# A change to a kernel

A Trainium2 kernel in raw Bass. Each change is traced through the code before it is run; then its result is given, and at the end why.

## The inputs

From the reference program:

~~~python
kernel_name = 'mk_dlrm_tower_d1_rec_r8_5c25bf'
~~~

The reference program's inputs, by name, type and shape:

~~~text
dense_ctx: float32 [1024, 16]
ids: int32 [1024, 39]
tbl_0: float32 [12500, 16]
tbl_1: float32 [1250, 16]
tbl_2: float32 [1000, 16]
tbl_3: float32 [12500, 16]
tbl_4: float32 [12500, 16]
tbl_5: float32 [12500, 16]
tbl_6: float32 [125000, 16]
tbl_7: float32 [125000, 16]
tbl_8: float32 [125000, 16]
tbl_9: float32 [125000, 16]
tbl_10: float32 [1250, 16]
tbl_11: float32 [125000, 16]
tbl_12: float32 [1000, 16]
tbl_13: float32 [1000, 16]
tbl_14: float32 [125000, 16]
tbl_15: float32 [1000, 16]
tbl_16: float32 [1250, 16]
tbl_17: float32 [125000, 16]
tbl_18: float32 [12500, 16]
tbl_19: float32 [12500, 16]
tbl_20: float32 [1000, 16]
tbl_21: float32 [1000, 16]
tbl_22: float32 [125000, 16]
tbl_23: float32 [1250, 16]
tbl_24: float32 [1000, 16]
tbl_25: float32 [1250, 16]
tbl_26: float32 [1250, 16]
tbl_27: float32 [125000, 16]
tbl_28: float32 [12500, 16]
tbl_29: float32 [1250, 16]
tbl_30: float32 [125000, 16]
tbl_31: float32 [1000, 16]
tbl_32: float32 [12500, 16]
tbl_33: float32 [1000, 16]
tbl_34: float32 [1000, 16]
tbl_35: float32 [12500, 16]
tbl_36: float32 [125000, 16]
tbl_37: float32 [1250, 16]
tbl_38: float32 [1250, 16]
W_top1: float32 [400, 512]
b_top1: float32 [512]
W_top2: float32 [512, 256]
b_top2: float32 [256]
W_top3: float32 [256, 1]
L0_rec_f0: float32 [1521, 128]
L0_rec_f1: float32 [4992, 128]
L0_rec_f2: float32 [4992, 128]
~~~

## The kernel

This version passes the check below.

~~~python
from contextlib import ExitStack
import numpy as np
import concourse.bass as bass
from concourse import mybir
F32 = mybir.dt.float32
F32R = mybir.dt.float32r
U32 = mybir.dt.uint32
ALU = mybir.AluOpType
ACT = mybir.ActivationFunctionType
AX_X = mybir.AxisListType.X
P = 128
B, F, D, G = 1024, 39, 16, 128
H1, H2 = 512, 256
DENSE = 16
TB = P // D
TILES = 4
GCOLS = TILES * P
BATCH = P
GROUPS = BATCH * D // GCOLS
STEPS = GROUPS * TILES
NBATCH = B // BATCH
NGROUP = GROUPS * NBATCH
SHIFTS = F // 2 + 1
SPT = P // F
KT = -(-SHIFTS // SPT)
KR = SPT * F
FX = F + 1
SHIFTED = 16 * (SHIFTS + SPT)
FB = 4
BANKS = -(-F // FB)
RING = 5
ACT_BANKS = (0, 3, 5, 8)
NA = len(ACT_BANKS)
DVE_BANKS = tuple(q for q in range(BANKS) if q not in ACT_BANKS)
MACS = sum(min(FB, F - FB * q) for q in DVE_BANKS)
CHAINS = 2
TERMS = NA * FB
W1_CHUNKS = 3
S3_BANK, X1_BANK, MISC_BANK = 5, 6, 7
SPLIT = (0, 1, 2, 3)
NS = len(SPLIT)
CIN1_ORDER = (0, 1, 4, 5, 6, 2, 3)
PRODUCTS = ((0, 1), (0, 4), (0, 7), (1, 1), (1, 4), (1, 7), (2, 1))
SCALARS = (1, 0)
S3_AT = 5
HIGHS = ((0, 6), (0, 9), (1, 2), (1, 5))
POOL_LOWS = {0: (0, 1), 1: (2, 3)}
CIN1 = ((1, 6), (1, 9), (2, 2), (2, 5), (2, 8), (3, 1), (3, 3))
STORE_X1, SPLIT_X1 = (3, 4), (3, 5)
CIN3 = (7, 8, 9)
L1_BANKS = ((6, 0, 1, 2), (3, 4, 0, 1))
L2_BANKS = ((6, 2), (3, 4))
L3_BANKS = (5, 2)
ROWS_AT = (9, 3)
TURNS = ((9, 7), (10, 0), (10, 4), (10, 8))
TREE = (8, 4, 2)
def layout_constants():
    mask = (np.arange(P)[:, None] // D == np.arange(TB)[None, :]).astype(np.float32)
    return mask, np.eye(P, dtype=np.float32)
def rows_of(k):
    return min(SPT, SHIFTS - SPT * k) * F
def pair_rows():
    s = np.arange(SHIFTS)[:, None]
    f = np.arange(F)[None, :]
    g = (f + s) % F
    return (f * F + g).reshape(-1), (g * F + f)[1:].reshape(-1)
def cin_tower(nc, dense_ctx, ids, tables, w_top1, b_top1, w_top2, b_top2, w_top3,
              w0_pair, w0_mirror, f1, f2, c_mask, c_eye, out):
    with ExitStack() as ctx:
        def sb(name, shape, dt=F32):
            return ctx.enter_context(nc.sbuf_tensor(name, shape, dt))
        def sem(name):
            return ctx.enter_context(nc.semaphore(name))
        w1_high = sb("w1_high", [P, F * G], F32R)
        w1_low = sb("w1_low", [P, F * G], F32R)
        w2 = sb("w2", [P, F, G])
        w0 = sb("w0", [KR, KT, G])
        w0_high = sb("w0_high", [KR, NS, G], F32R)
        w0_low = sb("w0_low", [KR, NS, G], F32R)
        mask = sb("mask", [P, TB])
        eye = sb("eye", [P, P])
        ids_now = sb("ids_now", [P, F], U32)
        x0_in = sb("x0_in", [P, F, D])
        x0_rows = sb("x0_rows", [P, 2, F * D])
        x0_cols = sb("x0_cols", [2 * F, BATCH * D])
        x0_copy = sb("x0_copy", [KR, GCOLS])
        prods = sb("prods", [P, KT, GCOLS])
        prods_high = sb("prods_high", [KR, NS, GCOLS], F32R)
        prods_low = sb("prods_low", [KR, NS, GCOLS], F32R)
        x1_high = sb("x1_high", [P, 2, GCOLS], F32R)
        x1_low = sb("x1_low", [P, 2, GCOLS], F32R)
        x0_scal = sb("x0_scal", [P, 2, TILES, FX])
        x0_diag = sb("x0_diag", [P, 2, TB, FX])
        terms = sb("terms", [P, 2, TERMS, G])
        x2 = sb("x2", [P, 2, G])
        s3 = sb("s3", [P, FX, BATCH])
        r1 = sb("r1", [P, B])
        r2 = sb("r2", [P, B])
        r3 = sb("r3", [P, B])
        wt1 = sb("wt1", [P, 3, H1])
        wt1_dense = sb("wt1_dense", [DENSE, H1])
        wt2 = sb("wt2", [P, H1 // P, H2])
        wt3 = sb("wt3", [P, H2 // P])
        bt1 = sb("bt1", [P, H1 // P])
        bt2 = sb("bt2", [P, H2 // P])
        dense_rows = sb("dense_rows", [P, NBATCH, DENSE])
        dense_t = sb("dense_t", [DENSE, B])
        w1_raw = s3[:, :, :].rearrange("p f b -> p (f b)")[:, 0:F * G]
        terms_flat = terms[:, :, :, :].rearrange("p a t g -> p (a t g)")
        w0_a, w0_b = (terms_flat[0:KR, i * KT * G:(i + 1) * KT * G] for i in range(2))
        h1 = terms_flat[:, 0:2 * H1 // P * 512].rearrange("p (h c n) -> p h c n", h=2, c=H1 // P)
        h2 = prods[:, 0:2 * H2 // P, :].rearrange("p (h c) n -> p h c n", h=2)
        y_row = x0_cols[0:1, 0:B]
        ps = ctx.enter_context(nc.psum_tensor("ps", [P, 8, 512], F32))
        s_ids = sem("ids_loaded")
        s_const = sem("constants_loaded")
        s_w1 = [sem(f"w1_loaded{c}") for c in range(W1_CHUNKS)]
        s_w0 = sem("w0_loaded")
        s_w2 = sem("w2_loaded")
        s_top = sem("mlp_weights_loaded")
        s_gather = sem("rows_gathered")
        s_ones = sem("ones_set")
        s_w1h = sem("w1_high_ready")
        s_w1l = sem("w1_low_ready")
        s_w0s = sem("w0_folded")
        s_w0h = sem("w0_high_ready")
        s_w0l = sem("w0_low_ready")
        s_rows = sem("rows_put_aside")
        s_turn = sem("x0_transposed")
        s_cols = sem("x0_cols_stored")
        s_shift = sem("shifted_rows_loaded")
        s_prod = sem("products_ready")
        s_high = sem("product_highs_ready")
        s_low1 = sem("product_lows_ready")
        s_x1 = sem("x1_summed")
        s_x1h = sem("x1_high_ready")
        s_x1l = sem("x1_low_ready")
        s_r1 = sem("r1_ready")
        s_st = sem("scalars_turned")
        s_scal = sem("scalars_stored")
        s_y = sem("y_bank_ready")
        s_ya = sem("y_bank_scaled")
        s_mac = sem("macs_done")
        s_tree = sem("partial_adds")
        s_x2 = sem("x2_ready")
        s_diag = sem("x0_diag_ready")
        s_s3 = sem("s3_summed")
        s_s3e = sem("s3_stored")
        s_l3 = sem("r3_summed")
        s_r = sem("r2_r3_stored")
        s_den = sem("dense_turned")
        s_dene = sem("dense_stored")
        s_h1 = sem("h1_summed")
        s_h1e = sem("h1_stored")
        s_h2 = sem("h2_summed")
        s_h2e = sem("h2_stored")
        s_out = sem("y_summed")
        s_oute = sem("y_stored")
        s_done = sem("output_written")
        CREDIT_A, CREDIT_MAC, CREDIT_X2, CREDIT_S3, CREDIT_S3E, CREDIT_R = NA, MACS, 2, 2, 1, 1
        def banks_before(kind, n):
            t, q = divmod(n, BANKS)
            return t * len(kind) + sum(1 for k in kind if k < q)
        def macs_before(n):
            t, q = divmod(n, BANKS)
            return t * MACS + sum(min(FB, F - FB * k) for k in DVE_BANKS if k < q)
        def prologue_then_batches(eng, step, prologue, tail):
            prologue()
            for u in range(2):
                step(0, u, False)
            with eng.Fori(0, NBATCH - 1) as bt:
                for u in range(2, STEPS + 2):
                    step(bt, u, False)
            for u in range(2, STEPS):
                step(NBATCH - 1, u, True)
            tail(NBATCH - 1)
        block = ctx.enter_context(nc.Block())
        @block.sync
        def _(sp):
            sp.dma_start(ids_now[:, :], ids[0:BATCH, :].bitcast(U32)).then_inc(s_ids, 16)
            sp.dma_start(w0_a.rearrange("r (k m) -> r k m", m=G), w0_pair.rearrange("k r m -> r k m")).then_inc(s_w0, 16)
            sp.dma_start(w0_b.rearrange("r (k m) -> r k m", m=G), w0_mirror.rearrange("k r m -> r k m")).then_inc(s_w0, 16)
            f1_v = f1.rearrange("(f g) m -> g f m", g=G)
            n = F // W1_CHUNKS
            for c in range(W1_CHUNKS):
                sp.dma_start(w1_raw[:, c * n * G:(c + 1) * n * G].rearrange("p (f m) -> p f m", m=G),
                             f1_v[:, c * n:(c + 1) * n, :]).then_inc(s_w1[c], 16)
            sp.dma_start(w2[:, :, :], f2.rearrange("(f g) m -> g f m", g=G)).then_inc(s_w2, 16)
            def load_ids(bt):
                sp.wait_ge(s_gather, bt * (16 * F))
                sp.dma_start(ids_now[:, :], ids[bass.ds(bt * BATCH, BATCH), :].bitcast(U32)) \
                    .then_inc(s_ids, 16)
            def shift(gf, j):
                if j > 0:
                    sp.wait_ge(s_x1, gf)
                at = j % GROUPS * GCOLS
                for i in range(SPT):
                    sp.dma_start(x0_copy[i * F:(i + 1) * F, :], x0_cols[0:F, at:at + GCOLS]) \
                        .then_inc(s_shift, 16)
                for n in range(SHIFTS):
                    k, i = divmod(n, SPT)
                    sp.dma_start(prods[i * F:(i + 1) * F, k, :], x0_cols[n:n + F, at:at + GCOLS]) \
                        .then_inc(s_shift, 16)
            load_ids(1)
            sp.wait_ge(s_cols, 1)
            shift(0, 0)
            with sp.Fori(0, NBATCH - 2) as bt:
                for j in range(1, GROUPS):
                    shift(bt * GROUPS + j, j)
                load_ids(bt + 2)
                shift(bt * GROUPS + GROUPS, GROUPS)
            for gf in range((NBATCH - 2) * GROUPS + 1, NGROUP):
                shift(gf, gf % GROUPS or GROUPS)
            for h in range(2):
                sp.wait_ge(s_oute, h + 1)
                sp.dma_start(out.rearrange("b o -> o b")[:, h * 512:(h + 1) * 512],
                             y_row[:, h * 512:(h + 1) * 512]).then_inc(s_done, 16)
            sp.wait_ge(s_done, 32)
        @block.gpsimd
        def _(pool):
            pool.sem_inc(s_x2, CREDIT_X2)
            def gather(f):
                pool.indirect_dma_start(
                    out=x0_in[:, f, :], out_offset=None, in_=tables[f],
                    in_offset=bass.IndirectOffsetOnAxis(ap=ids_now[:, f:f + 1], axis=0),
                ).then_inc(s_gather, 16)
            def split_low(gf, i):
                pool.wait_ge(s_high, gf * NS + i + 1)
                nc.gpsimd.tensor_tensor(prods_low[:, i, :], prods[0:KR, SPLIT[i], :],
                                        prods_high[:, i, :].bitcast(F32), ALU.subtract).then_inc(s_low1, 1)
            def prologue():
                pool.wait_ge(s_ids, 16)
                for f in range(F):
                    gather(f)
                for i in range(NS):
                    split_low(0, i)
            def add_up(bt, u, front=True):
                gf = bt * GROUPS + u // TILES + 1
                if front:
                    for i in POOL_LOWS.get(u % TILES, ()):
                        split_low(gf, i)
                t = terms[:, u % 2]
                pool.wait_ge(s_ya, bt * (STEPS * NA) + NA * (u + 1) + CREDIT_A)
                pool.wait_ge(s_mac, bt * (STEPS * MACS) + MACS * (u + 1) + CREDIT_MAC)
                for i, n in enumerate(TREE):
                    if i:
                        pool.wait_ge(s_tree, bt * (STEPS * len(TREE)) + len(TREE) * u + i)
                    nc.gpsimd.tensor_tensor(t[:, 0:n], t[:, 0:n], t[:, n:2 * n], ALU.add).then_inc(s_tree, 1)
                pool.wait_ge(s_tree, bt * (STEPS * len(TREE)) + len(TREE) * (u + 1))
                pool.wait_ge(s_s3, bt * STEPS + u - 1 + CREDIT_S3)
                nc.gpsimd.tensor_tensor(x2[:, u % 2], t[:, 0], t[:, 1], ALU.add).then_inc(s_x2, 1)
            def share(done, n, steps):
                left = F - done
                return range(done + left * n // steps, done + left * (n + 1) // steps)
            prologue()
            pool.wait_ge(s_ids, 2 * 16)
            pool.wait_ge(s_rows, 1)
            wanted, ahead = ROWS_AT[0], 12
            for f in range(ahead):
                gather(f)
            for u in range(wanted):
                if u < wanted - 1:
                    for f in share(ahead, u, wanted - 1):
                        gather(f)
                add_up(0, u)
            with pool.Fori(0, NBATCH - 2) as bt:
                pool.wait_ge(s_ids, (bt + 3) * 16)
                pool.wait_ge(s_rows, bt + 2)
                add_up(bt, wanted)
                for n in range(STEPS - 1):
                    for f in share(0, n, STEPS - 1):
                        gather(f)
                    add_up(bt, wanted + 1 + n)
            for u in range(wanted, 2 * STEPS):
                add_up(NBATCH - 2, u, u < 2 * STEPS - TILES)
        @block.tensor
        def _(pe):
            pe.sem_inc(s_s3, CREDIT_S3)
            def may_turn(bt, r):
                if r == 0:
                    pe.wait_ge(s_rows, bt + 2)
                    pe.wait_ge(s_scal, bt * GROUPS + GROUPS)
                else:
                    pe.wait_ge(s_cols, (bt + 1) * 4 + r)
            def turn(r, bank):
                rows = x0_rows[:, :, :].rearrange("p t (f d) -> p (t f) d", d=D)
                for i in range(4):
                    mm = nc.tensor.transpose(ps[0:2 * F, bank, i * P:(i + 1) * P],
                                             rows[:, :, 4 * r + i], eye[:, :])
                mm.then_inc(s_turn, 1)
            def turn_scalars(gf, j):
                pe.wait_ge(s_const, 16 * 2)
                pe.wait_ge(s_scal, gf)
                if j == GROUPS:
                    pe.wait_ge(s_cols, gf + 4)
                for t in range(TILES):
                    at = (j % GROUPS * TILES + t) * P
                    mm = nc.tensor.transpose(ps[:, MISC_BANK, t * F:(t + 1) * F],
                                             x0_cols[0:F, at:at + P], eye[0:F, 0:F])
                mm.then_inc(s_st, 1)
            def cin1(gf, k, first=False, cols=None):
                if k == CIN1_ORDER[0] and not first:
                    pe.wait_ge(s_r1, gf)
                rows = rows_of(k)
                if k in SPLIT:
                    i = SPLIT.index(k)
                    pe.wait_ge(s_low1, gf * NS + i + 1)
                    passes = ((w0_high[:, i, :], prods_high[:, i, :]), (w0_low[:, i, :], prods_high[:, i, :]),
                              (w0_high[:, i, :], prods_low[:, i, :]))
                else:
                    pe.wait_ge(s_prod, gf * KT + k + 1)
                    passes = ((w0[0:rows, k, :], prods[0:rows, k, :]),)
                if cols is not None:
                    pe.wait_ge(s_cols, cols)
                for n, (w, x) in enumerate(passes):
                    mm = nc.tensor.matmul(ps[:, X1_BANK, :], w, x, start=(k == CIN1_ORDER[0] and n == 0),
                                          stop=(k == CIN1_ORDER[-1] and n == len(passes) - 1))
                if k == CIN1_ORDER[-1]:
                    mm.then_inc(s_x1, 1)
            def cin2(bt, u, q, turn_next):
                n = BANKS * u + q
                old = n - RING
                if old % BANKS in ACT_BANKS:
                    pe.wait_ge(s_ya, bt * (STEPS * NA) + banks_before(ACT_BANKS, old + 1) + CREDIT_A)
                else:
                    pe.wait_ge(s_mac, bt * (STEPS * MACS) + macs_before(old + 1) + CREDIT_MAC)
                if u % TILES == 0 and q == 0:
                    pe.wait_ge(s_x1h, bt * GROUPS + u // TILES + 1)
                    pe.wait_ge(s_x1l, bt * GROUPS + u // TILES + 1)
                par, at = u // TILES % 2, u % TILES * P
                width = min(FB, F - FB * q) * G
                y = ps[:, n % RING, 0:width]
                high = w1_high[:, q * FB * G:q * FB * G + width]
                low = w1_low[:, q * FB * G:q * FB * G + width]
                nc.tensor.matmul(y, x1_high[:, par, at:at + P], high, start=True, stop=False)
                nc.tensor.matmul(y, x1_high[:, par, at:at + P], low, start=False, stop=False)
                if turn_next:
                    may_turn(bt, TURNS.index((u, q)))
                nc.tensor.matmul(y, x1_low[:, par, at:at + P], high, start=False, stop=True) \
                    .then_inc(s_y, 1)
            def sum_s3(bt, u):
                pe.wait_ge(s_x2, bt * STEPS + u - 1 + CREDIT_X2)
                pe.wait_ge(s_diag, bt * STEPS + u - 1)
                pe.wait_ge(s_s3e, bt * STEPS + u - 2 + CREDIT_S3E)
                nc.tensor.matmul(ps[:, S3_BANK, 0:TB * FX], x2[:, u % 2, :],
                                 x0_diag[:, u % 2].rearrange("p b f -> p (b f)"),
                                 start=True, stop=True).then_inc(s_s3, 1)
            def cin3(bt, lo, hi, scalars=NGROUP):
                if lo == 0:
                    pe.wait_ge(s_s3e, bt * STEPS + STEPS + CREDIT_S3E)
                    pe.wait_ge(s_scal, scalars)
                for f in range(lo, hi):
                    mm = nc.tensor.matmul(ps[:, MISC_BANK, 0:BATCH], w2[:, f, :], s3[:, f, :],
                                          start=(f == 0), stop=(f == F - 1))
                if hi == F:
                    mm.then_inc(s_l3, 1)
            def prologue():
                pe.wait_ge(s_const, 16 * 2)
                pe.wait_ge(s_top, 16 * 7)
                for c in range(NBATCH // 4):
                    for i in range(4):
                        mm = nc.tensor.transpose(ps[0:DENSE, c, i * P:(i + 1) * P],
                                                 dense_rows[:, 4 * c + i, :], eye[:, :])
                    mm.then_inc(s_den, 1)
                pe.wait_ge(s_dene, NBATCH // 4)
                pe.wait_ge(s_rows, 1)
                for r in range(4):
                    turn(r, r)
                pe.wait_ge(s_cols, 1)
                turn_scalars(0, 0)
                pe.wait_ge(s_w0s, 1)
                pe.wait_ge(s_w0h, NS)
                pe.wait_ge(s_w0l, NS)
                for k in CIN1_ORDER:
                    cin1(0, k, True)
                pe.wait_ge(s_w1h, W1_CHUNKS)
                pe.wait_ge(s_w1l, W1_CHUNKS)
                pe.wait_ge(s_cols, 4)
                pe.wait_ge(s_w2, 16)
            def step(bt, u, last):
                tile, j = u % TILES, u // TILES + 1
                front = not (last and j == GROUPS)
                gf = bt * GROUPS + j
                for q in range(BANKS):
                    turns = not last and (u, q) in TURNS
                    if (tile, q) == SCALARS and j == 2:
                        pe.wait_ge(s_r, bt * 2 + CREDIT_R)
                    cin2(bt, u, q, turns)
                    if q == S3_AT and u >= 2:
                        sum_s3(bt, u)
                    if turns:
                        turn(TURNS.index((u, q)), MISC_BANK)
                    if front and (tile, q) == SCALARS:
                        turn_scalars(gf, j)
                    if front and (tile, q) in CIN1:
                        n = CIN1.index((tile, q))
                        cin1(gf, CIN1_ORDER[n], False, bt * 4 + 8 if n == KT - 1 and j == GROUPS - 1 and not last else None)
                    if u == STEPS + 1 and q in CIN3:
                        part = CIN3.index(q)
                        cin3(bt, F * part // len(CIN3), F * (part + 1) // len(CIN3), gf + 1)
            def layer1(h):
                cols = slice(h * 512, (h + 1) * 512)
                terms1 = [(wt1_dense, dense_t)] + [(wt1[:, k, :], x) for k, x in enumerate((r1, r2, r3))]
                for c, bank in enumerate(L1_BANKS[h]):
                    if h == 0 and bank < RING:
                        pe.wait_ge(s_ya, NBATCH * STEPS * NA + CREDIT_A)
                        pe.wait_ge(s_mac, NBATCH * STEPS * MACS + CREDIT_MAC)
                    for k, (w, x) in enumerate(terms1):
                        mm = nc.tensor.matmul(ps[:, bank, :], w[:, c * P:(c + 1) * P], x[:, cols],
                                              start=(k == 0), stop=(k == len(terms1) - 1))
                    mm.then_inc(s_h1, 1)
            def layer2(h):
                for c, bank in enumerate(L2_BANKS[h]):
                    for k in range(H1 // P):
                        if c == 0:
                            pe.wait_ge(s_h1e, 4 * h + k + 1)
                        mm = nc.tensor.matmul(ps[:, bank, :], wt2[:, k, c * P:(c + 1) * P],
                                              h1[:, h, k, :], start=(k == 0), stop=(k == H1 // P - 1))
                    mm.then_inc(s_h2, 1)
            def layer3(h):
                for k in range(H2 // P):
                    pe.wait_ge(s_h2e, 2 * h + k + 1)
                    mm = nc.tensor.matmul(ps[0:1, L3_BANKS[h], :], wt3[:, k:k + 1], h2[:, h, k, :],
                                          start=(k == 0), stop=(k == H2 // P - 1))
                mm.then_inc(s_out, 1)
            def tail(bt):
                sum_s3(bt, STEPS)
                pe.wait_ge(s_r1, NGROUP)
                layer1(0)
                sum_s3(bt, STEPS + 1)
                layer2(0)
                cin3(bt, 0, F)
                layer3(0)
                pe.wait_ge(s_r, 2 * NBATCH + CREDIT_R)
                layer1(1)
                layer2(1)
                layer3(1)
            prologue_then_batches(pe, step, prologue, tail)
        @block.scalar
        def _(act):
            act.dma_start(eye[:, :], c_eye[:, :]).then_inc(s_const, 16)
            act.dma_start(mask[:, :], c_mask[:, :]).then_inc(s_const, 16)
            act.dma_start(wt1[:, :, :], w_top1[0:3 * P, :].rearrange("(k p) n -> p k n", p=P)) \
                .then_inc(s_top, 16)
            act.dma_start(wt1_dense[:, :], w_top1[3 * P:3 * P + DENSE, :]).then_inc(s_top, 16)
            act.dma_start(wt2[:, :, :], w_top2.rearrange("(k p) n -> p k n", p=P)).then_inc(s_top, 16)
            act.dma_start(wt3[:, :], w_top3[:, :]).then_inc(s_top, 16)
            act.dma_start(bt1[:, :], b_top1[:, :]).then_inc(s_top, 16)
            act.dma_start(bt2[:, :], b_top2[:, :]).then_inc(s_top, 16)
            act.dma_start(dense_rows[:, :, :], dense_ctx.rearrange("(c p) k -> p c k", p=P)) \
                .then_inc(s_top, 16)
            act.sem_inc(s_ya, CREDIT_A)
            act.sem_inc(s_s3e, CREDIT_S3E)
            act.sem_inc(s_r, CREDIT_R)
            def put_aside(bt):
                act.wait_ge(s_gather, (bt + 1) * (16 * F))
                nc.scalar.activation(
                    x0_rows[:, :, :],
                    x0_in[:, :, :].rearrange("p f d -> p (f d)").unsqueeze(1).to_broadcast([P, 2, F * D]),
                    ACT.Copy).then_inc(s_rows, 1)
            def store_cols(bt, r):
                if r == 0:
                    act.wait_ge(s_shift, bt * (GROUPS * SHIFTED))
                act.wait_ge(s_turn, bt * 4 + r + 1)
                nc.scalar.activation(
                    x0_cols[:, :].rearrange("k (b d) -> k d b", d=D)[:, 4 * r:4 * r + 4, :],
                    ps[0:2 * F, MISC_BANK, :].rearrange("k (d b) -> k d b", d=4), ACT.Copy).then_inc(s_cols, 1)
            def store_first_cols(samples, n):
                act.wait_ge(s_turn, 4)
                nc.scalar.activation(
                    x0_cols[:, :].rearrange("k (b d) -> k d b", d=D)[:, :, samples],
                    ps[0:2 * F, 0:4, :].rearrange("k r (d b) -> k (r d) b", d=4)[:, :, samples],
                    ACT.Copy).then_inc(s_cols, n)
            def store_scalars(gf, j, guard):
                act.wait_ge(s_st, gf + 1)
                if guard:
                    act.wait_ge(s_diag, (gf - 1) * TILES)
                nc.scalar.activation(x0_scal[:, j % 2, :, 0:F],
                                     ps[:, MISC_BANK, 0:TILES * F].rearrange("p (t f) -> p t f", f=F),
                                     ACT.Copy).then_inc(s_scal, 1)
            def split_high(gf, i):
                act.wait_ge(s_prod, gf * KT + SPLIT[i] + 1)
                nc.scalar.activation(prods_high[:, i, :], prods[0:KR, SPLIT[i], :], ACT.Copy).then_inc(s_high, 1)
            def store_x1(gf, j):
                act.wait_ge(s_x1, gf + 1)
                nc.scalar.activation(x1_high[:, j % 2, :], ps[:, X1_BANK, :], ACT.Copy).then_inc(s_x1h, 1)
            def scale(bt, u, q):
                if q == ACT_BANKS[0]:
                    act.wait_ge(s_x2, bt * STEPS + u - 1 + CREDIT_X2)
                    if u % TILES == 0:
                        act.wait_ge(s_scal, bt * GROUPS + u // TILES + 1)
                act.wait_ge(s_y, bt * (STEPS * BANKS) + BANKS * u + q + 1)
                for i in range(FB):
                    f = FB * q + i
                    op = nc.scalar.activation(
                        terms[:, u % 2, FB * ACT_BANKS.index(q) + i, :],
                        ps[:, (BANKS * u + q) % RING, i * G:(i + 1) * G], ACT.Copy,
                        scale=x0_scal[:, u // TILES % 2, u % TILES, f:f + 1])
                op.then_inc(s_ya, 1)
            def store_s3(bt, u):
                if u == 2:
                    act.wait_ge(s_r, bt * 2 + CREDIT_R)
                act.wait_ge(s_s3, bt * STEPS + u - 1 + CREDIT_S3)
                at = (u - 2) * TB
                nc.scalar.activation(s3[:, :, at:at + TB],
                                     ps[:, S3_BANK, 0:TB * FX].rearrange("p (b f) -> p f b", f=FX),
                                     ACT.Copy).then_inc(s_s3e, 1)
            def store_r(bt):
                act.wait_ge(s_s3e, bt * STEPS + STEPS + CREDIT_S3E)
                nc.scalar.activation(r2[:, bass.ds(bt * BATCH, BATCH)], s3[:, F, :], ACT.Copy).then_inc(s_r, 1)
                act.wait_ge(s_l3, bt + 1)
                nc.scalar.activation(r3[:, bass.ds(bt * BATCH, BATCH)], ps[:, MISC_BANK, 0:BATCH],
                                     ACT.Copy).then_inc(s_r, 1)
            def prologue():
                act.wait_ge(s_w0s, 1)
                for i, k in enumerate(SPLIT):
                    nc.scalar.activation(w0_high[:, i, :], w0[:, k, :], ACT.Copy).then_inc(s_w0h, 1)
                n = F // W1_CHUNKS * G
                for c in range(W1_CHUNKS):
                    act.wait_ge(s_w1[c], 16)
                    nc.scalar.activation(w1_high[:, c * n:(c + 1) * n], w1_raw[:, c * n:(c + 1) * n],
                                         ACT.Copy).then_inc(s_w1h, 1)
                for c in range(NBATCH // 4):
                    act.wait_ge(s_den, c + 1)
                    nc.scalar.activation(dense_t[:, c * 512:(c + 1) * 512], ps[0:DENSE, c, :],
                                         ACT.Copy).then_inc(s_dene, 1)
                put_aside(0)
                store_first_cols(slice(0, GCOLS // D), 1)
                act.wait_ge(s_ones, 1)
                store_scalars(0, 0, False)
                store_first_cols(slice(GCOLS // D, BATCH), 3)
                for i in range(NS):
                    split_high(0, i)
                store_x1(0, 0)
            def step(bt, u, last):
                tile, j = u % TILES, u // TILES + 1
                front = not (last and j == GROUPS)
                gf = bt * GROUPS + j
                for q in range(BANKS):
                    if q in ACT_BANKS:
                        scale(bt, u, q)
                    if q == S3_AT + 1 and u >= 2:
                        store_s3(bt, u)
                    if not last and (u, q) == ROWS_AT:
                        put_aside(bt + 1)
                    if not last and (u, q) in TURNS:
                        store_cols(bt + 1, TURNS.index((u, q)))
                    if front and (tile, q) == SCALARS:
                        store_scalars(gf, j, True)
                    if front and (tile, q) in HIGHS:
                        split_high(gf, HIGHS.index((tile, q)))
                    if front and (tile, q) == STORE_X1:
                        store_x1(gf, j)
                if u == STEPS + 1:
                    store_r(bt)
            def store_h1(h):
                for c, bank in enumerate(L1_BANKS[h]):
                    act.wait_ge(s_h1, 4 * h + c + 1)
                    nc.scalar.activation(h1[:, h, c, :], ps[:, bank, :], ACT.Relu,
                                         bias=bt1[:, c:c + 1]).then_inc(s_h1e, 1)
            def store_h2(h):
                for c, bank in enumerate(L2_BANKS[h]):
                    act.wait_ge(s_h2, 2 * h + c + 1)
                    nc.scalar.activation(h2[:, h, c, :], ps[:, bank, :], ACT.Relu,
                                         bias=bt2[:, c:c + 1]).then_inc(s_h2e, 1)
            def store_y(h):
                act.wait_ge(s_out, h + 1)
                nc.scalar.activation(y_row[:, h * 512:(h + 1) * 512], ps[0:1, L3_BANKS[h], :],
                                     ACT.Copy).then_inc(s_oute, 1)
            def tail(bt):
                store_s3(bt, STEPS)
                store_h1(0)
                store_s3(bt, STEPS + 1)
                store_h2(0)
                store_r(bt)
                store_y(0)
                store_h1(1)
                store_h2(1)
                store_y(1)
            prologue_then_batches(act, step, prologue, tail)
        @block.vector
        def _(dve):
            dve.sem_inc(s_mac, CREDIT_MAC)
            def multiply(gf, k):
                if k == 0:
                    dve.wait_ge(s_shift, gf * SHIFTED + SHIFTED)
                rows = rows_of(k)
                nc.vector.tensor_tensor(prods[0:rows, k, :], prods[0:rows, k, :], x0_copy[0:rows, :],
                                        ALU.mult).then_inc(s_prod, 1)
            def split_x1(gf, j):
                dve.wait_ge(s_x1h, gf + 1)
                nc.vector.tensor_tensor(x1_low[:, j % 2, :], ps[:, X1_BANK, :],
                                        x1_high[:, j % 2, :].bitcast(F32), ALU.subtract).then_inc(s_x1l, 1)
                nc.vector.tensor_reduce(r1[:, bass.ds(gf * (GCOLS // D), GCOLS // D)],
                                        ps[:, X1_BANK, :].rearrange("p (b d) -> p b d", d=D),
                                        AX_X, ALU.add).then_inc(s_r1, 1)
            def mac(bt, u, q):
                if q == DVE_BANKS[0]:
                    dve.wait_ge(s_ya, bt * (STEPS * NA) + NA * u + 1 + CREDIT_A)
                    if u % TILES == 0:
                        dve.wait_ge(s_scal, bt * GROUPS + u // TILES + 1)
                dve.wait_ge(s_y, bt * (STEPS * BANKS) + BANKS * u + q + 1)
                done = macs_before(q)
                for i in range(min(FB, F - FB * q)):
                    f, n = FB * q + i, done + i
                    acc = terms[:, u % 2, n % CHAINS, :]
                    y = ps[:, (BANKS * u + q) % RING, i * G:(i + 1) * G]
                    x0 = x0_scal[:, u // TILES % 2, u % TILES, f:f + 1]
                    if n >= CHAINS:
                        dve.wait_ge(s_mac, bt * (STEPS * MACS) + MACS * u + n - CHAINS + 1 + CREDIT_MAC)
                    nc.vector.scalar_tensor_tensor(out=acc, in0=y, scalar=x0, in1=acc, op0=ALU.mult,
                                                   op1=ALU.add).then_inc(s_mac, 1)
            def diagonal(bt, u):
                dve.wait_ge(s_s3, bt * STEPS + u - 2 + CREDIT_S3)
                t = u - 1
                nc.vector.tensor_tensor(
                    x0_diag[:, t % 2],
                    x0_scal[:, t // TILES % 2, t % TILES, :].unsqueeze(1).to_broadcast([P, TB, FX]),
                    mask[:, :].unsqueeze(2).to_broadcast([P, TB, FX]), ALU.mult).then_inc(s_diag, 1)
            def prologue():
                nc.vector.memset(x0_scal[:, :, :, :], 1.0).then_inc(s_ones, 1)
                dve.wait_ge(s_w0, 32)
                nc.vector.tensor_tensor(w0[:, :, :].rearrange("r k m -> r (k m)"), w0_a, w0_b, ALU.add) \
                    .then_inc(s_w0s, 1)
                dve.wait_ge(s_w0h, NS)
                for i, k in enumerate(SPLIT):
                    nc.vector.tensor_tensor(w0_low[:, i, :], w0[:, k, :], w0_high[:, i, :].bitcast(F32),
                                            ALU.subtract).then_inc(s_w0l, 1)
                n = F // W1_CHUNKS * G
                for c in range(W1_CHUNKS):
                    dve.wait_ge(s_w1h, c + 1)
                    nc.vector.tensor_tensor(w1_low[:, c * n:(c + 1) * n], w1_raw[:, c * n:(c + 1) * n],
                                            w1_high[:, c * n:(c + 1) * n].bitcast(F32), ALU.subtract) \
                        .then_inc(s_w1l, 1)
                for k in range(KT):
                    multiply(0, k)
                split_x1(0, 0)
            def step(bt, u, last):
                tile, j = u % TILES, u // TILES + 1
                front = not (last and j == GROUPS)
                gf = bt * GROUPS + j
                for q in range(BANKS):
                    if q in DVE_BANKS:
                        mac(bt, u, q)
                    if q == 2 and u >= 1:
                        diagonal(bt, u)
                    if front and (tile, q) in PRODUCTS:
                        multiply(gf, PRODUCTS.index((tile, q)))
                    if front and (tile, q) == SPLIT_X1:
                        split_x1(gf, j)
            prologue_then_batches(dve, step, prologue, lambda bt: diagonal(bt, STEPS))
TOP = ("W_top1", "b_top1", "W_top2", "b_top2", "W_top3")
def kernel(**inputs):
    import concourse.bacc as bacc
    from concourse.bass_utils import run_bass_kernel_spmd
    rows, mirror = pair_rows()
    f0 = np.asarray(inputs["L0_rec_f0"])
    w0_pair = np.zeros((KT * KR, G), f0.dtype)
    w0_pair[:SHIFTS * F] = f0[rows]
    w0_mirror = np.zeros((KT * KR, G), f0.dtype)
    w0_mirror[F:SHIFTS * F] = f0[mirror]
    c_mask, c_eye = layout_constants()
    named = {"dense_ctx": inputs["dense_ctx"], "ids": inputs["ids"]}
    named |= {f"tbl_{f}": inputs[f"tbl_{f}"] for f in range(F)}
    named |= {name: inputs[name] for name in TOP}
    for name in ("b_top1", "b_top2", "W_top3"):
        named[name] = np.asarray(inputs[name]).reshape(-1, P).T
    named |= {"w0_pair": w0_pair.reshape(KT, KR, G), "w0_mirror": w0_mirror.reshape(KT, KR, G),
              "f1": inputs["L0_rec_f1"], "f2": inputs["L0_rec_f2"],
              "c_mask": c_mask, "c_eye": c_eye}
    nc = bacc.Bacc("TRN2", target_bir_lowering=False, num_devices=1)
    arrays, ap = {}, {}
    for name, x in named.items():
        a = np.ascontiguousarray(x)
        arrays["in_" + name] = a
        ap[name] = nc.dram_tensor("in_" + name, a.shape, mybir.dt.from_np(a.dtype), kind="ExternalInput").ap()
    out = nc.dram_tensor("out_y", (B, 1), F32, kind="ExternalOutput").ap()
    cin_tower(nc, ap["dense_ctx"], ap["ids"], [ap[f"tbl_{f}"] for f in range(F)],
              *[ap[name] for name in TOP], ap["w0_pair"], ap["w0_mirror"], ap["f1"], ap["f2"],
              ap["c_mask"], ap["c_eye"], out)
    r = run_bass_kernel_spmd(nc, [arrays], core_ids=[0])
    return r.results[0]["out_y"]
~~~

## The check

Each version is built for the chip and then run in the instruction-level simulator with its race detector on. The run must end, and the outputs must be finite and agree with the reference within bounds. A version can fail by a data race, a semaphore race, a deadlock, NaN or inf, wrong values, a read of memory that it has not written, or a refusal by the build. The simulator fills memory that was never written with NaN and refuses most reads of bytes that still belong to an earlier tile.

## Change 1, to the kernel above

~~~diff
--- before.py
+++ after.py
@@ -25,7 +25,8 @@
 KT = -(-SHIFTS // SPT)
 KR = SPT * F
 FX = F + 1
-SHIFTED = 16 * (SHIFTS + SPT)
+CYCLIC = KR + KT - 1
+MOVED = 16 * (KT - 1)
 FB = 4
 BANKS = -(-F // FB)
 RING = 5
@@ -57,13 +58,11 @@
 def layout_constants():
     mask = (np.arange(P)[:, None] // D == np.arange(TB)[None, :]).astype(np.float32)
     return mask, np.eye(P, dtype=np.float32)
-def rows_of(k):
-    return min(SPT, SHIFTS - SPT * k) * F
 def pair_rows():
-    s = np.arange(SHIFTS)[:, None]
-    f = np.arange(F)[None, :]
-    g = (f + s) % F
-    return (f * F + g).reshape(-1), (g * F + f)[1:].reshape(-1)
+    k, i, f = np.ogrid[:KT, :SPT, :F]
+    g, h = (f - KT * i) % F, (f + k) % F
+    apart = KT * i + k + 0 * f
+    return g * F + h, h * F + g, apart
 def cin_tower(nc, dense_ctx, ids, tables, w_top1, b_top1, w_top2, b_top2, w_top3,
               w0_pair, w0_mirror, f1, f2, c_mask, c_eye, out):
     with ExitStack() as ctx:
@@ -81,9 +80,9 @@
         eye = sb("eye", [P, P])
         ids_now = sb("ids_now", [P, F], U32)
         x0_in = sb("x0_in", [P, F, D])
-        x0_rows = sb("x0_rows", [P, 2, F * D])
-        x0_cols = sb("x0_cols", [2 * F, BATCH * D])
-        x0_copy = sb("x0_copy", [KR, GCOLS])
+        x0_rows = sb("x0_rows", [P, CYCLIC * D])
+        x0_cols = sb("x0_cols", [CYCLIC, BATCH * D])
+        x0_first = sb("x0_first", [KR, 2, GCOLS])
         prods = sb("prods", [P, KT, GCOLS])
         prods_high = sb("prods_high", [KR, NS, GCOLS], F32R)
         prods_low = sb("prods_low", [KR, NS, GCOLS], F32R)
@@ -128,7 +127,8 @@
         s_rows = sem("rows_put_aside")
         s_turn = sem("x0_transposed")
         s_cols = sem("x0_cols_stored")
-        s_shift = sem("shifted_rows_loaded")
+        s_first = sem("first_factor_moved")
+        s_moved = sem("second_factors_moved")
         s_prod = sem("products_ready")
         s_high = sem("product_highs_ready")
         s_low1 = sem("product_lows_ready")
@@ -190,27 +190,32 @@
                 sp.wait_ge(s_gather, bt * (16 * F))
                 sp.dma_start(ids_now[:, :], ids[bass.ds(bt * BATCH, BATCH), :].bitcast(U32)) \
                     .then_inc(s_ids, 16)
-            def shift(gf, j):
+            def move_first(j):
+                at = j % GROUPS * GCOLS
+                for i in range(SPT):
+                    row = -KT * i % F
+                    sp.dma_start(x0_first[i * F:(i + 1) * F, j % 2, :], x0_cols[row:row + F, at:at + GCOLS]) \
+                        .then_inc(s_first, 16)
+            def move(gf, j):
                 if j > 0:
                     sp.wait_ge(s_x1, gf)
+                if j % GROUPS == 0:
+                    move_first(j)
                 at = j % GROUPS * GCOLS
-                for i in range(SPT):
-                    sp.dma_start(x0_copy[i * F:(i + 1) * F, :], x0_cols[0:F, at:at + GCOLS]) \
-                        .then_inc(s_shift, 16)
-                for n in range(SHIFTS):
-                    k, i = divmod(n, SPT)
-                    sp.dma_start(prods[i * F:(i + 1) * F, k, :], x0_cols[n:n + F, at:at + GCOLS]) \
-                        .then_inc(s_shift, 16)
+                for k in range(1, KT):
+                    sp.dma_start(prods[0:KR, k, :], x0_cols[k:k + KR, at:at + GCOLS]).then_inc(s_moved, 16)
+                if j % GROUPS < GROUPS - 1:
+                    move_first(j + 1)
             load_ids(1)
-            sp.wait_ge(s_cols, 1)
-            shift(0, 0)
+            sp.wait_ge(s_cols, 4)
+            move(0, 0)
             with sp.Fori(0, NBATCH - 2) as bt:
                 for j in range(1, GROUPS):
-                    shift(bt * GROUPS + j, j)
+                    move(bt * GROUPS + j, j)
                 load_ids(bt + 2)
-                shift(bt * GROUPS + GROUPS, GROUPS)
+                move(bt * GROUPS + GROUPS, GROUPS)
             for gf in range((NBATCH - 2) * GROUPS + 1, NGROUP):
-                shift(gf, gf % GROUPS or GROUPS)
+                move(gf, gf % GROUPS or GROUPS)
             for h in range(2):
                 sp.wait_ge(s_oute, h + 1)
                 sp.dma_start(out.rearrange("b o -> o b")[:, h * 512:(h + 1) * 512],
@@ -254,7 +259,7 @@
                 return range(done + left * n // steps, done + left * (n + 1) // steps)
             prologue()
             pool.wait_ge(s_ids, 2 * 16)
-            pool.wait_ge(s_rows, 1)
+            pool.wait_ge(s_rows, 2)
             wanted, ahead = ROWS_AT[0], 12
             for f in range(ahead):
                 gather(f)
@@ -265,7 +270,7 @@
                 add_up(0, u)
             with pool.Fori(0, NBATCH - 2) as bt:
                 pool.wait_ge(s_ids, (bt + 3) * 16)
-                pool.wait_ge(s_rows, bt + 2)
+                pool.wait_ge(s_rows, bt * 2 + 4)
                 add_up(bt, wanted)
                 for n in range(STEPS - 1):
                     for f in share(0, n, STEPS - 1):
@@ -278,14 +283,14 @@
             pe.sem_inc(s_s3, CREDIT_S3)
             def may_turn(bt, r):
                 if r == 0:
-                    pe.wait_ge(s_rows, bt + 2)
+                    pe.wait_ge(s_rows, bt * 2 + 4)
                     pe.wait_ge(s_scal, bt * GROUPS + GROUPS)
                 else:
                     pe.wait_ge(s_cols, (bt + 1) * 4 + r)
             def turn(r, bank):
-                rows = x0_rows[:, :, :].rearrange("p t (f d) -> p (t f) d", d=D)
+                rows = x0_rows[:, :].rearrange("p (f d) -> p f d", d=D)
                 for i in range(4):
-                    mm = nc.tensor.transpose(ps[0:2 * F, bank, i * P:(i + 1) * P],
+                    mm = nc.tensor.transpose(ps[0:CYCLIC, bank, i * P:(i + 1) * P],
                                              rows[:, :, 4 * r + i], eye[:, :])
                 mm.then_inc(s_turn, 1)
             def turn_scalars(gf, j):
@@ -301,7 +306,6 @@
             def cin1(gf, k, first=False, cols=None):
                 if k == CIN1_ORDER[0] and not first:
                     pe.wait_ge(s_r1, gf)
-                rows = rows_of(k)
                 if k in SPLIT:
                     i = SPLIT.index(k)
                     pe.wait_ge(s_low1, gf * NS + i + 1)
@@ -309,7 +313,7 @@
                               (w0_high[:, i, :], prods_low[:, i, :]))
                 else:
                     pe.wait_ge(s_prod, gf * KT + k + 1)
-                    passes = ((w0[0:rows, k, :], prods[0:rows, k, :]),)
+                    passes = ((w0[:, k, :], prods[0:KR, k, :]),)
                 if cols is not None:
                     pe.wait_ge(s_cols, cols)
                 for n, (w, x) in enumerate(passes):
@@ -363,7 +367,7 @@
                                                  dense_rows[:, 4 * c + i, :], eye[:, :])
                     mm.then_inc(s_den, 1)
                 pe.wait_ge(s_dene, NBATCH // 4)
-                pe.wait_ge(s_rows, 1)
+                pe.wait_ge(s_rows, 2)
                 for r in range(4):
                     turn(r, r)
                 pe.wait_ge(s_cols, 1)
@@ -454,22 +458,23 @@
             act.sem_inc(s_r, CREDIT_R)
             def put_aside(bt):
                 act.wait_ge(s_gather, (bt + 1) * (16 * F))
-                nc.scalar.activation(
-                    x0_rows[:, :, :],
-                    x0_in[:, :, :].rearrange("p f d -> p (f d)").unsqueeze(1).to_broadcast([P, 2, F * D]),
-                    ACT.Copy).then_inc(s_rows, 1)
+                rows = x0_in[:, :, :].rearrange("p f d -> p (f d)")
+                nc.scalar.activation(x0_rows[:, 0:SPT * F * D].rearrange("p (t x) -> p t x", t=SPT),
+                                     rows.unsqueeze(1).to_broadcast([P, SPT, F * D]), ACT.Copy).then_inc(s_rows, 1)
+                nc.scalar.activation(x0_rows[:, SPT * F * D:], rows[:, 0:(CYCLIC - SPT * F) * D],
+                                     ACT.Copy).then_inc(s_rows, 1)
             def store_cols(bt, r):
                 if r == 0:
-                    act.wait_ge(s_shift, bt * (GROUPS * SHIFTED))
+                    act.wait_ge(s_moved, bt * (GROUPS * MOVED))
                 act.wait_ge(s_turn, bt * 4 + r + 1)
                 nc.scalar.activation(
                     x0_cols[:, :].rearrange("k (b d) -> k d b", d=D)[:, 4 * r:4 * r + 4, :],
-                    ps[0:2 * F, MISC_BANK, :].rearrange("k (d b) -> k d b", d=4), ACT.Copy).then_inc(s_cols, 1)
+                    ps[0:CYCLIC, MISC_BANK, :].rearrange("k (d b) -> k d b", d=4), ACT.Copy).then_inc(s_cols, 1)
             def store_first_cols(samples, n):
                 act.wait_ge(s_turn, 4)
                 nc.scalar.activation(
                     x0_cols[:, :].rearrange("k (b d) -> k d b", d=D)[:, :, samples],
-                    ps[0:2 * F, 0:4, :].rearrange("k r (d b) -> k (r d) b", d=4)[:, :, samples],
+                    ps[0:CYCLIC, 0:4, :].rearrange("k r (d b) -> k (r d) b", d=4)[:, :, samples],
                     ACT.Copy).then_inc(s_cols, n)
             def store_scalars(gf, j, guard):
                 act.wait_ge(s_st, gf + 1)
@@ -581,12 +586,15 @@
         @block.vector
         def _(dve):
             dve.sem_inc(s_mac, CREDIT_MAC)
-            def multiply(gf, k):
+            def multiply(gf, j, k):
                 if k == 0:
-                    dve.wait_ge(s_shift, gf * SHIFTED + SHIFTED)
-                rows = rows_of(k)
-                nc.vector.tensor_tensor(prods[0:rows, k, :], prods[0:rows, k, :], x0_copy[0:rows, :],
-                                        ALU.mult).then_inc(s_prod, 1)
+                    dve.wait_ge(s_first, (gf + 1) * (16 * SPT))
+                if k == 1:
+                    dve.wait_ge(s_moved, (gf + 1) * MOVED)
+                at = j % GROUPS * GCOLS
+                second = prods[0:KR, k, :] if k else x0_cols[0:KR, at:at + GCOLS]
+                nc.vector.tensor_tensor(prods[0:KR, k, :], second, x0_first[:, j % 2, :], ALU.mult) \
+                    .then_inc(s_prod, 1)
             def split_x1(gf, j):
                 dve.wait_ge(s_x1h, gf + 1)
                 nc.vector.tensor_tensor(x1_low[:, j % 2, :], ps[:, X1_BANK, :],
@@ -633,7 +641,7 @@
                                             w1_high[:, c * n:(c + 1) * n].bitcast(F32), ALU.subtract) \
                         .then_inc(s_w1l, 1)
                 for k in range(KT):
-                    multiply(0, k)
+                    multiply(0, 0, k)
                 split_x1(0, 0)
             def step(bt, u, last):
                 tile, j = u % TILES, u // TILES + 1
@@ -645,7 +653,7 @@
                     if q == 2 and u >= 1:
                         diagonal(bt, u)
                     if front and (tile, q) in PRODUCTS:
-                        multiply(gf, PRODUCTS.index((tile, q)))
+                        multiply(gf, j, PRODUCTS.index((tile, q)))
                     if front and (tile, q) == SPLIT_X1:
                         split_x1(gf, j)
             prologue_then_batches(dve, step, prologue, lambda bt: diagonal(bt, STEPS))
@@ -653,19 +661,18 @@
 def kernel(**inputs):
     import concourse.bacc as bacc
     from concourse.bass_utils import run_bass_kernel_spmd
-    rows, mirror = pair_rows()
+    rows, mirror, apart = pair_rows()
     f0 = np.asarray(inputs["L0_rec_f0"])
-    w0_pair = np.zeros((KT * KR, G), f0.dtype)
-    w0_pair[:SHIFTS * F] = f0[rows]
-    w0_mirror = np.zeros((KT * KR, G), f0.dtype)
-    w0_mirror[F:SHIFTS * F] = f0[mirror]
+    zero = np.zeros((), f0.dtype)
+    w0_pair = np.where((apart < SHIFTS)[..., None], f0[rows], zero).reshape(KT, KR, G)
+    w0_mirror = np.where(((apart > 0) & (apart < SHIFTS))[..., None], f0[mirror], zero).reshape(KT, KR, G)
     c_mask, c_eye = layout_constants()
     named = {"dense_ctx": inputs["dense_ctx"], "ids": inputs["ids"]}
     named |= {f"tbl_{f}": inputs[f"tbl_{f}"] for f in range(F)}
     named |= {name: inputs[name] for name in TOP}
     for name in ("b_top1", "b_top2", "W_top3"):
         named[name] = np.asarray(inputs[name]).reshape(-1, P).T
-    named |= {"w0_pair": w0_pair.reshape(KT, KR, G), "w0_mirror": w0_mirror.reshape(KT, KR, G),
+    named |= {"w0_pair": w0_pair, "w0_mirror": w0_mirror,
               "f1": inputs["L0_rec_f1"], "f2": inputs["L0_rec_f2"],
               "c_mask": c_mask, "c_eye": c_eye}
     nc = bacc.Bacc("TRN2", target_bir_lowering=False, num_devices=1)
~~~

### Trace

1. The hunks, in order.
- Constants: `SHIFTED` gives way to `CYCLIC` = 117+6 = 123 and `MOVED` = 16·6 = 96.
- `pair_rows` is rewritten and returns `apart`; `rows_of` goes.
- Buffers: `x0_rows` [128, 1968], `x0_cols` [123, 2048], and `x0_first` [117, 2, 512] for `x0_copy`.
- Semaphores: `s_first` and `s_moved` replace `s_shift`.
- SP: `move_first` and `move` replace `shift`; the first wait becomes `s_cols` 4.
- Pool and PE: `s_rows` thresholds double; `turn` writes 123 PSUM partitions; `cin1` uses 117 rows for every k.
- ACT: `put_aside` is two copies; `store_cols` waits on `s_moved`.
- DVE: `multiply` takes `j`, reads `x0_cols` for k=0, and waits on the two new semaphores.
- Host: the weights are masked by `apart`.

2. Algebra. Row i·39+f of `x0_cols[k:k+KR]` holds field (f+k)%39, provided row c of `x0_cols` holds field c%39. `put_aside` writes three copies (columns 0 to 1871) and then `rows[:, 0:6*16]`, so rows 117 to 122 are fields 0 to 5. `row = -KT * i % F` gives 0, 32, 25, and the largest row read is 70. The factors are therefore fields (f-7i)%39 and (f+k)%39, at distance 7i+k, from 0 to 20. Distance 20 is masked by `apart < SHIFTS`, and the mirror is dropped at distance 0. Each unordered pair is counted once. The `ogrid` shapes broadcast to (7,3,39), and the reshape gives (7,117,128). Values agree with the reference if the data arrive.

3. Space and operands. Growth is 2880 B in `x0_rows` and 2048 B in `x0_first`. The sum of all `sb` tensors per partition is about 200,800 B; the Trainium skill's SBUF page leaves about 208 KiB, 212,992 B. It fits. The new DVE product has SBUF operands all starting at partition 0. The transposes write 512 B pieces of one bank.

4. `s_rows`: each `put_aside` adds 2. The first waits ask for 2; `bt * 2 + 4` asks for batch bt+1's two copies. The x0 gathers of the next batch start only after both copies have read `x0_in`. This closes on `pool.wait_ge(s_rows, bt * 2 + 4)`.

5. Start-up deadlock? SP now waits for `s_cols` 4. ACT adds 1, then `store_scalars(0, 0, False)` needs `s_st`, which PE raises in `turn_scalars(0, 0)` after `s_cols` 1. ACT then adds 3. None of these needs SP's moves, so there is no cycle.

6. Does `multiply` at k=0 overwrite `prods[:,0]` while the previous group is still read? Its `s_first` DMAs may be issued early, after only `s_x1 >= gf-1`. But DVE ran `split_x1` of the previous group earlier in its program, with `dve.wait_ge(s_x1h, ...)`. That follows `s_x1`, hence the `s_low1` waits in `cin1`, hence Pool's and ACT's reads. Ordered. For k ≥ 1 the DMA follows `sp.wait_ge(s_x1, gf)`, and all readers of the last group are behind that.

7. Is the `x0_first` slot reused safely? `move(gf)` writes slot (j+1)%2, last read by the products of group gf-1. `s_x1 >= gf` implies those products are done. Ordered.

8. Is `x0_cols` overwritten too soon? `store_cols(bt+1, 0)` at (9,7) waits only on `s_moved` for the DMAs. However, ACT has already passed `split_high(4bt+3, 0)` at (8,6), whose `s_prod` wait follows the k=0 product of the batch's last group. That product follows its `s_first` wait, so both the direct read and the first-factor DMAs are behind ACT, for that last group. In the other direction, `move(GROUPS)` follows `s_x1` of a group whose last `cin1` waited for `s_cols` bt*4+8. Ordered.

9. `s_moved`: at gf=0 six DMAs bring it to 96, and DVE waits for 96 at k=1. The next six DMAs are issued after `s_x1 >= 1`, so after DVE's wait has passed. At any time only one group's increments are outstanding, and the wait asks for all of them. Sound.

10. `s_first`: can increments of another group meet the wait? Trip gf=0, j=0. `move_first(0)` issues three DMAs into slot 0, each adding 16. Six `prods` DMAs follow on `s_moved`. Then `if j % GROUPS < GROUPS - 1: move_first(j + 1)` issues three more into slot 1, again on `s_first`. SP executes no wait between the two calls. Six DMAs, 96 increments in all, are then allowed in flight on one semaphore.

DVE's `dve.wait_ge(s_first, (gf + 1) * (16 * SPT))` asks for 48. Two DMAs of slot 0 plus one of slot 1 also make 48, as do many partial mixtures. The DMA page of the Trainium skill says completion is not FIFO per issuing engine, and that two DMAs in flight sharing a semaphore let a later one's early increments fill the earlier count. It asks for one semaphore per in-flight slot. The six intervening DMAs carry no barrier.

11. Does a middle trip restore the order? At gf=1, `sp.wait_ge(s_x1, 1)` says group 0 is done, and so covers `move_first(0)`. The DMAs for group 1 were issued in `move(0,0)` and nothing shows them complete; `move(1,1)` then issues those of group 2. DVE waits for 96, while group 1's remaining increments and group 2's up to 48 compete. The fault recurs at gf=2. At gf=3 no next first factor is sent until `move(GROUPS)` waits for `s_x1` 4, so that trip is clean. At gf=4 `move_first` is again sent twice in one call, as at gf=0.

12. Correction to step 8: its conclusion stands for the last group of a batch, since no later `s_first` increments can then be outstanding. The ambiguity stays with groups 0 to 2 of each batch.

13. The consequence is twofold. The wait for 48 can be met by different increments, and so the DVE read of `x0_first[:, 0, :]` is not strictly ordered after its DMA writes. The cause is the shared count, so a semaphore race is the direct name and a data race its shadow. If a simulated queue happens to finish in order, values would be right, but the ordering would still be unproved.

14. Forecast. Algebra, space, slot reuse and the other thresholds close. The remaining fault is `s_first`, with two groups of DMAs outstanding and a wait on the first, met already in the prologue at gf=0. The first failure expected is a semaphore race on the wait for 48; a data race on `x0_first` ranks second, and a pass needs the detector to take one queue's completions as ordered.

Verdict before the run: it fails with a semaphore race (chance of passing: 13 in 100).

### Result

The version failed with a semaphore race.

~~~text
SemaphoreRace: SP (I-71) increments semaphore 118:first_factor_moved from 48 to 64 and is not ordered after DVE (I-4982)'s wait for it >= 48, which can be met by SP (I-62) (incremented it to 16), SP (I-63) (incremented it to 32), SP (I-64) (incremented it to 48) and also by SP (I-63) (incremented it to 32), SP (I-64) (incremented it to 48) and this update: on hardware the wait may pass after either.
~~~

## Trying a fix

Step 10 found it: `s_first` (118) counts slot 0 by I-62, I-63 and I-64, and I-71 belongs to slot 1, raising 48 to 64 unordered after DVE's I-4982. A repair can give each slot its own count; step 9 holds, so `s_moved` stays.

~~~diff
--- before.py
+++ after.py
@@ -128,5 +128,5 @@
         s_turn = sem("x0_transposed")
         s_cols = sem("x0_cols_stored")
-        s_first = sem("first_factor_moved")
+        s_first = [sem(f"first_factor_moved{i}") for i in range(2)]
         s_moved = sem("second_factors_moved")
         s_prod = sem("products_ready")
@@ -196,5 +196,5 @@
                     row = -KT * i % F
                     sp.dma_start(x0_first[i * F:(i + 1) * F, j % 2, :], x0_cols[row:row + F, at:at + GCOLS]) \
-                        .then_inc(s_first, 16)
+                        .then_inc(s_first[j % 2], 16)
             def move(gf, j):
                 if j > 0:
@@ -589,5 +589,5 @@
             def multiply(gf, j, k):
                 if k == 0:
-                    dve.wait_ge(s_first, (gf + 1) * (16 * SPT))
+                    dve.wait_ge(s_first[j % 2], (gf + 2 - j % 2) * (8 * SPT))
                 if k == 1:
                     dve.wait_ge(s_moved, (gf + 1) * MOVED)
~~~

Group g+2 is the next user of g's semaphore, and its DMAs follow `s_x1 >= g+1`, hence DVE's wait for g. The thresholds run 48, 48, 96, 96, 144 for groups 0 to 4, and `GROUPS` is even, so parity survives batch borders. One more semaphore is used. The remaining risk is a second fault hidden behind the early stop, most likely around the reuse of `x0_cols` at a batch border, where the waits appear to close. Chance of passing: 88 in 100.

The patched version passed the check.

The run confirms that a count for each slot removes the race, and that the new thresholds neither deadlock nor leave another race behind it; the patched version was not run on a chip. The patch cures the fault. It adds no wait, keeps both `move_first` calls in one trip with their overlap, and costs one more semaphore. The three hunks form one change and were run together.

## Why change 1 failed

The rule comes from the Trainium skill's DMA page: a shared count short of the full total does not tell which of the DMAs in flight has landed, so the page gives each in-flight slot its own semaphore. With the patch, each semaphore has one group outstanding, and the wait asks for all of that group's increments.

Before the change, `shift` also used one semaphore, but it waited on `s_x1` before the next group's DMAs, and DVE waited for the full group count.

A chip could be harmed: that page reports stale reads when two DMAs in flight share a semaphore. Not run.

The trace in hindsight. Step 10 decided it, and it holds, as do steps 11 and 12 on which groups are exposed. Recounted: rows 0, 32 and 25 with maximum 70; distances 0 to 20; 200,796 B in step 3; the clean trip at gf=3. The data race on `x0_first` that step 13 calls a shadow is not named by the message. It is the same fault's other face, and the patched version lacks it because each slot's wait is exact. The patched version keeps the algebra, `s_moved` and `s_rows` unchanged, so those closures hold in the simulator.

To carry over. When a change prefetches the next buffer's DMAs before the consumer has waited for the current ones, check whether both groups raise the same semaphore. If they do, and the second group's increments are ordered neither after that wait nor after the increments it counts, the wait can be met by the second's increments. Count each in-flight slot on its own semaphore, order the second group behind one of the two, or wait for the full count of everything outstanding.
